# A change to a kernel

A Trainium2 kernel in raw Bass. Each change is traced through the code before it is run; then its result is given, and at the end why.

## The inputs

From the reference program:

~~~python
kernel_name = 'mk_rec_standalone_d1_rec_r8_2bf238'
_drawn_inputs = setup_inputs
def setup_inputs(seed: int=0):
    np.random.seed(seed)
    _w = jnp.asarray
    def _rec_inputs():
        import jax
        import jax.numpy as jnp
        _rk = jax.random.key(seed)
        r_behavior_emb = -0.000161372 + 0.999968 * jax.random.normal(jax.random.fold_in(_rk, 1), (512, 200, 128), jnp.float32)
        r_candidate_emb = 0.00222621 + 0.99962 * jax.random.normal(jax.random.fold_in(_rk, 2), (512, 128), jnp.float32)
        return (r_behavior_emb, r_candidate_emb)
    r_behavior_emb, r_candidate_emb = _rec_inputs()
    def _L0_rec_setup():
        import jax, jax.numpy as jnp
        import numpy as np
        B, S, E = (512, 200, 128)
        ATT_H, MLP_H = (128, 256)
        def _glorot(key, shape):
            fan_in, fan_out = (shape[0], shape[1])
            lim = np.sqrt(6.0 / (fan_in + fan_out)).astype(np.float32)
            return jax.random.uniform(key, shape, jnp.float32, -lim, lim)
        key = jax.random.key(seed)
        ks = jax.random.split(key, 10)
        return {'behavior_emb': jax.random.normal(ks[0], (B, S, E), jnp.float32), 'candidate_emb': jax.random.normal(ks[1], (B, E), jnp.float32), 'fc1_w': _glorot(ks[2], (2 * E, ATT_H)), 'fc1_b': jnp.zeros((ATT_H,), jnp.float32), 'fc2_w': _glorot(ks[3], (ATT_H, 1)), 'fc2_b': jnp.zeros((1,), jnp.float32), 'mlp1_w': _glorot(ks[4], (2 * E, MLP_H)), 'mlp1_b': jnp.zeros((MLP_H,), jnp.float32), 'mlp2_w': _glorot(ks[5], (MLP_H, 1)), 'mlp2_b': jnp.zeros((1,), jnp.float32)}
    _L0_rec_all = _L0_rec_setup()
    _L0_rec_in = {k: v for k, v in _L0_rec_all.items() if k in ('fc1_w', 'fc1_b', 'fc2_w', 'fc2_b', 'mlp1_w', 'mlp1_b', 'mlp2_w', 'mlp2_b')}
    del _L0_rec_all
    return {'r_behavior_emb': r_behavior_emb, 'r_candidate_emb': r_candidate_emb, 'L0_rec_fc1_w': _L0_rec_in['fc1_w'], 'L0_rec_fc1_b': _L0_rec_in['fc1_b'], 'L0_rec_fc2_w': _L0_rec_in['fc2_w'], 'L0_rec_fc2_b': _L0_rec_in['fc2_b'], 'L0_rec_mlp1_w': _L0_rec_in['mlp1_w'], 'L0_rec_mlp1_b': _L0_rec_in['mlp1_b'], 'L0_rec_mlp2_w': _L0_rec_in['mlp2_w'], 'L0_rec_mlp2_b': _L0_rec_in['mlp2_b']}
def setup_inputs(seed=0):
    import zlib
    import numpy as np
    out = dict(_drawn_inputs(seed))
    spreads = {'L0_rec_fc1_b': (0.0, 0.8), 'L0_rec_mlp1_b': (0.0, 0.1)}
    factors = {}
    for name, (base, spread) in spreads.items():
        noise = np.random.default_rng([zlib.crc32(name.encode()), seed]).standard_normal(out[name].shape)
        drawn = base * np.exp(spread * noise) if base else spread * noise
        out[name] = jnp.asarray(drawn.astype(out[name].dtype))
    for name, factor in factors.items():
        out[name] = (out[name] * factor).astype(out[name].dtype)
    return out
~~~

## The kernel

This version passes the check below.

~~~python
from contextlib import ExitStack
import concourse.bass as bass
from concourse import mybir
F32 = mybir.dt.float32
F32R = mybir.dt.float32r
ALU = mybir.AluOpType
ACT = mybir.ActivationFunctionType
AX = mybir.AxisListType
P = 128
PARTS = 8
ROWS = P // PARTS
Q = 32
GROUPS = P // Q
HALF = GROUPS // 2
EACH = Q // PARTS
TILES = 25
WIDTH = TILES * Q
BANK = 512
RUN = (TILES + 1) // 2
X_BUFS = 4
XT_BUFS = 4
Z_BUFS = 3
Z_SHORT = (6, 14)
PHASE_AT = 1
WARM_UP = 7
TAIL = 4
FIRST_COLS = {"ident": P, "row_mask": 3 * ROWS, "fold": Q, "row_first": ROWS, "own_row": EACH, "same_row": P,
              "w_b": P, "w_c": P, "b1": 1, "f2": 1, "b2": 1}
LATER_COLS = {"w_mlp": 4 * P, "b_mlp": 2, "w_out": 2, "b_out": 1}
def rotation(n, short):
    count = X_BUFS * GROUPS
    slots = list(range(n))
    for g in range(n, 2 * count):
        by_age = sorted(range(n), key=lambda b: max(i for i, used in enumerate(slots) if used == b))
        slots.append(by_age[1 if g % count in short else 0])
    assert slots[:count] == slots[count:]
    used = [next(d for d in range(1, count) if slots[count + g - d] == slots[g]) for g in range(count)]
    return slots[:count], used
Z_SLOTS, Z_BACK = rotation(Z_BUFS, Z_SHORT)
def attention_pooling_kernel(nc, behavior, behavior_t, candidate, first, later, out):
    B, S, E = behavior.shape
    H = P
    assert E == P and S == PARTS * TILES
    CHUNKS = B // ROWS
    NB = B // P
    assert CHUNKS % X_BUFS == 0 and X_BUFS == XT_BUFS == GROUPS == 4
    PART_CHUNKS = [(0, CHUNKS - TAIL), (CHUNKS - TAIL, CHUNKS)]
    CAND_PARTS = [(0, 1), (1, NB)]
    behavior_v = behavior.rearrange("(c r) (a t) e -> c (r a) (t e)", r=ROWS, a=PARTS)
    with ExitStack() as ctx:
        def sb(name, shape, dt=F32):
            return ctx.enter_context(nc.sbuf_tensor(name, shape, dt))
        def sem(name):
            return ctx.enter_context(nc.semaphore(name))
        x = [sb(f"x{i}", [P, TILES * E]) for i in range(X_BUFS)]
        xt = [sb(f"xt{i}", [P, GROUPS, WIDTH]) for i in range(XT_BUFS)]
        xh = [sb(f"xh{i}", [P, WIDTH], F32R) for i in range(GROUPS)]
        xl = [sb(f"xl{i}", [P, WIDTH], F32R) for i in range(GROUPS)]
        hidden = [sb(f"hidden{i}", [P, GROUPS, TILES, Q]) for i in range(2)]
        scores = [sb(f"scores{i}", [P, RUN * Q]) for i in range(2)]
        part_max = sb("part_max", [P, Q])
        part_max_t = sb("part_max_t", [P, Q])
        row_max_t = sb("row_max_t", [P, EACH])
        row_max = sb("row_max", [P, Q])
        exp_bias = [sb(f"exp_bias{i}", [P, 1]) for i in range(2)]
        weights = [sb(f"weights{i}", [P, TILES]) for i in range(2)]
        weights_by_row = [sb(f"weights_by_row{i}", [P, TILES, 2 * ROWS]) for i in range(2)]
        weight_sums = sb("weight_sums", [P, CHUNKS, 2])
        pooled4 = sb("pooled4", [P, P])
        pooled_t = sb("pooled_t", [P, B])
        cand = sb("cand", [P, NB, E])
        cand_t = sb("cand_t", [P, B])
        first_sb = sb("first_sb", [P, sum(FIRST_COLS.values())])
        later_sb = sb("later_sb", [P, sum(LATER_COLS.values())])
        def part_of(tile, cols, name):
            names = list(cols)
            at = sum(cols[n] for n in names[:names.index(name)])
            return tile[:, at:at + cols[name]]
        ident, row_mask, fold, row_first, own_row, same_row, w_b, w_c, b1, f2, b2 = (
            part_of(first_sb, FIRST_COLS, n) for n in FIRST_COLS)
        w_mlp, b_mlp, w_out, b_out = (part_of(later_sb, LATER_COLS, n) for n in LATER_COLS)
        w_mlp = w_mlp.rearrange("p (n h) -> p n h", n=2)
        pair_half = [slice(0, ROWS), slice(ROWS, 2 * ROWS)]
        row_mask = row_mask[:, ROWS:2 * ROWS]
        w_hi = sb("w_hi", [P, H], F32R)
        w_lo = sb("w_lo", [P, H], F32R)
        zeros = sb("zeros", [P, Q])
        f2_col = sb("f2_col", [P, Q])
        ones = sb("ones", [P, P])
        neg_bias = sb("neg_bias", [P, B])
        bias = sb("bias", [P, B])
        neg_f2 = sb("neg_f2", [P, 1])
        bias_f2 = sb("bias_f2", [P, B])
        shift_sel = sb("shift_sel", [P, CHUNKS, EACH])
        shift = sb("shift", [P, CHUNKS])
        sums = sb("sums", [P, CHUNKS])
        inv_sums = sb("inv_sums", [P, CHUNKS])
        inv_sel = sb("inv_sel", [P, CHUNKS, ROWS])
        pooled_n = sb("pooled_n", [P, B])
        z_all = sb("z_all", [P, 2, B])
        logit = sb("logit", [P, 2, B // GROUPS])
        quarter = [(b - a) * ROWS // GROUPS for a, b in PART_CHUNKS]
        z_ps = [ctx.enter_context(nc.psum_tensor(f"z_ps{i}", [P, 2 * BANK], F32)) for i in range(Z_BUFS)]
        s_ps = ctx.enter_context(nc.psum_tensor("s_ps", [P, BANK], F32))
        u_ps = ctx.enter_context(nc.psum_tensor("u_ps", [P, BANK], F32))
        end_z = [z_ps[Z_SLOTS[(X_BUFS - 1) * GROUPS + g]] for g in (1, 2, 3)]
        assert len({Z_SLOTS[(X_BUFS - 1) * GROUPS + g] for g in (1, 2, 3)}) == 3
        mlp_ps = [[end_z[0][:, 0:BANK], end_z[0][:, BANK:2 * BANK]], [s_ps[:, :], u_ps[:, :]]]
        inverse_ps = [end_z[1][:, 0:BANK], end_z[1][:, BANK:2 * BANK]]
        last_pair_ps = end_z[2][:, 0:BANK]
        logit_ps = end_z[2][:, BANK:2 * BANK]
        xt_piece = [sem(f"xt_piece{i}") for i in range(GROUPS - 1)]
        xt_loaded = [sem(f"xt_loaded{i}") for i in range(XT_BUFS)]
        x_loaded = [sem(f"x_loaded{i}") for i in range(X_BUFS)]
        first_loaded = sem("first_loaded")
        cand_loaded = [sem(f"cand_loaded{i}") for i in range(2)]
        later_loaded = sem("later_loaded")
        ones_made = sem("ones_made")
        f2_col_made = sem("f2_col_made")
        part_max_cleared = sem("part_max_cleared")
        w_hi_made = sem("w_hi_made")
        w_lo_made = sem("w_lo_made")
        cand_t_done = sem("cand_t_done")
        cand_t_copied = sem("cand_t_copied")
        bias_done = sem("bias_done")
        setup_step = sem("setup_step")
        neg_f2_made = sem("neg_f2_made")
        bias_f2_made = sem("bias_f2_made")
        bias_made = sem("bias_made")
        shift_done = sem("shift_done")
        shift_made = sem("shift_made")
        xh_made = sem("xh_made")
        xl_made = sem("xl_made")
        z_done = sem("z_done")
        hidden_made = sem("hidden_made")
        relu_made = sem("relu_made")
        scores_done = sem("scores_done")
        softmax_step = sem("softmax_step")
        weights_made = sem("weights_made")
        rows_cleared = sem("rows_cleared")
        masked = sem("masked")
        last_masked = sem("last_masked")
        warm = sem("warm")
        pooled_done = sem("pooled_done")
        pooled4_copied = sem("pooled4_copied")
        pooled_t_done = sem("pooled_t_done")
        u_free = sem("u_free")
        mlp_step = sem("mlp_step")
        row_sums_done = sem("row_sums_done")
        inv_done = sem("inv_done")
        z_all_done = sem("z_all_done")
        z_all_relu = sem("z_all_relu")
        logit_done = sem("logit_done")
        logit_made = sem("logit_made")
        stored = sem("stored")
        SOFTMAX_STEPS = 6
        FIRST = 3
        LAST = CHUNKS - 1
        def periods(body):
            def run(eng):
                for c in range(FIRST):
                    body(c, c % X_BUFS, c)
                with eng.Fori(0, (CHUNKS - FIRST - 1) // X_BUFS) as turn:
                    for j in range(FIRST, FIRST + X_BUFS):
                        body(turn * X_BUFS + j, j % X_BUFS, FIRST)
                body(LAST, LAST % X_BUFS, LAST)
            return run
        def loads(c, q):
            return (c + (X_BUFS - q)) * (16 // X_BUFS)
        def z_view(q, g):
            return z_ps[Z_SLOTS[q * GROUPS + g]]
        def score_runs(buf):
            return scores[buf][:, :].rearrange("p (t r) -> p r t", r=Q)[:, 0:2, :]
        block = ctx.enter_context(nc.Block())
        @block.sync
        def _(sp):
            candidate_v = candidate.rearrange("(n p) e -> p n e", p=P)
            arrivals = [*xt_piece, xt_loaded[0]]
            for g, arrived in enumerate(arrivals):
                sp.dma_start(xt[0][:, g, :], behavior_t[0, :, g, :]).then_inc(arrived, 16)
                if g in (0, 1):
                    a, b = CAND_PARTS[g]
                    sp.dma_start(cand[:, a:b, :], candidate_v[:, a:b, :]).then_inc(cand_loaded[g], 16)
            def load_transposed(c, buf):
                if buf is None:
                    buf = c
                else:
                    sp.wait_ge(xl_made, (c + (1 - XT_BUFS)) * GROUPS)
                sp.dma_start(xt[buf][:, :, :], behavior_t[c, :, :, :]).then_inc(xt_loaded[buf], 16)
            def load(c, buf):
                if buf is None:
                    buf = c
                else:
                    sp.wait_ge(pooled_done, c + (1 - X_BUFS))
                sp.dma_start(x[buf][:, :], behavior_v[c, :, :]).then_inc(x_loaded[buf], 16)
            load_transposed(1, None)
            for c in range(2, X_BUFS):
                load_transposed(c, None)
                load(c - 2, None)
            sp.dma_start(later_sb[:, :], later).then_inc(later_loaded, 16)
            for c in range(X_BUFS, 2 * X_BUFS):
                load_transposed(c, c - X_BUFS)
                load(c - 2, None if c - 2 < X_BUFS else c - 2 - X_BUFS)
            with sp.Fori(0, CHUNKS // X_BUFS - 2) as turn:
                for j in range(X_BUFS):
                    c = turn * X_BUFS + (2 * X_BUFS + j)
                    load_transposed(c, j)
                    load(c - 2, (j + 2) % X_BUFS)
            load(LAST - 1, X_BUFS - 2)
            load(LAST, X_BUFS - 1)
            for part, (a, b) in enumerate(PART_CHUNKS):
                sp.wait_ge(logit_made, part + 1)
                sp.dma_start(out[a * ROWS:b * ROWS].rearrange("(g n) -> g n", g=GROUPS),
                             logit[0:P:Q, part, 0:quarter[part]]).then_inc(stored, 16)
            sp.wait_ge(stored, 2 * 16)
        @block.gpsimd
        def _(pool):
            nc.gpsimd.memset(ones[:, :], 1.0).then_inc(ones_made, 1)
            for buf in range(2):
                nc.gpsimd.memset(weights_by_row[buf][:, :, :], 0.0).then_inc(rows_cleared, 1)
            pool.wait_ge(rows_cleared, 2)
            pool.wait_ge(first_loaded, 16)
            def mask_weights(c, buf, early):
                pool.wait_ge(weights_made, c * 2 + 2)
                if not early:
                    pool.wait_ge(pooled_done, c - 1)
                nc.gpsimd.tensor_tensor(
                    weights_by_row[buf][:, :, pair_half[buf]],
                    weights[buf][:, :].unsqueeze(2).to_broadcast([P, TILES, ROWS]),
                    row_mask.unsqueeze(1).to_broadcast([P, TILES, ROWS]), ALU.mult).then_inc(masked, 1)
            for c in range(3):
                mask_weights(c, c % 2, c < 2)
            with pool.Fori(0, (CHUNKS - 4) // 2) as turn:
                for j in range(3, 5):
                    mask_weights(turn * 2 + j, j % 2, False)
        @block.scalar
        def _(act):
            act.dma_start(first_sb[:, :], first).then_inc(first_loaded, 16)
            act.wait_ge(setup_step, 1)
            nc.scalar.copy(part_max[:, :], zeros[:, :]).then_inc(part_max_cleared, 1)
            act.wait_ge(first_loaded, 16)
            nc.scalar.copy(w_hi[:, :], w_b).then_inc(w_hi_made, 1)
            nc.scalar.mul(neg_f2[:, :], f2, -1.0).then_inc(neg_f2_made, 1)
            def copy_candidates(part):
                a, b = CAND_PARTS[part]
                act.wait_ge(cand_t_done, part + 1)
                nc.scalar.copy(cand_t[:, a * P:b * P], s_ps[:, a * P:b * P]).then_inc(cand_t_copied, 1)
            def high_half(c, q, g, loaded, early):
                if loaded is not None:
                    act.wait_ge(loaded[0], loaded[1])
                if not early:
                    act.wait_ge(z_done, c * GROUPS + (g + 1 - GROUPS))
                nc.scalar.copy(xh[g][:, :], xt[q][:, g, :]).then_inc(xh_made, 1)
            def exponents(c, buf, early):
                act.wait_ge(softmax_step, c * SOFTMAX_STEPS + SOFTMAX_STEPS)
                if not early:
                    act.wait_ge(masked, c - 1)
                runs = score_runs(buf)
                nc.scalar.activation(weights[buf][:, 0:RUN], runs[:, 1, :], ACT.Exp, bias=exp_bias[buf][:, :],
                                     accum_out=weight_sums[:, c, 0:1]).then_inc(weights_made, 1)
                nc.scalar.activation(weights[buf][:, RUN:TILES], runs[:, 0, 2 * RUN - TILES:RUN], ACT.Exp,
                                     bias=exp_bias[buf][:, :],
                                     accum_out=weight_sums[:, c, 1:2]).then_inc(weights_made, 1)
            def copy_pooled4(c, bank):
                act.wait_ge(pooled_done, c + 1)
                nc.scalar.copy(pooled4[:, :], bank[:, 0:P]).then_inc(pooled4_copied, 2)
            def copy_pooled_t(c, bank):
                act.wait_ge(pooled_t_done, c + 1)
                nc.scalar.copy(pooled_t[:, bass.ds((c - 1) * ROWS, 2 * ROWS)],
                               bank[:, P:P + 2 * ROWS]).then_inc(u_free, 2)
            def bias_times_f2():
                act.wait_ge(setup_step, 3)
                act.wait_ge(neg_f2_made, 1)
                nc.scalar.mul(bias_f2[:, :], neg_bias[:, :], neg_f2[:, :]).then_inc(bias_f2_made, 1)
            def positive_bias(part):
                a, b = (n * P for n in CAND_PARTS[part])
                act.wait_ge(setup_step, part + 2)
                nc.scalar.mul(bias[:, a:b], neg_bias[:, a:b], -1.0).then_inc(bias_made, 1)
            def biased_relu(c, q, g, phase):
                act.wait_ge(z_done, c * GROUPS + (g + 1))
                if phase <= 1 and g == 1:
                    act.wait_ge(bias_made, 1 + phase)
                if phase >= 2 and g == 1:
                    act.wait_ge(scores_done, c - 1)
                z = z_view(q, g)[:, 0:WIDTH].rearrange("p (t r) -> p t r", r=Q)
                for b in range(EACH):
                    mine = slice(b * PARTS, (b + 1) * PARTS)
                    op = nc.scalar.activation(hidden[q % 2][:, g, :, mine], z[:, :, mine], ACT.Relu,
                                              bias=bias[:, bass.ds(c * ROWS + g * EACH + b, 1)])
                op.then_inc(relu_made, 1)
            def relu(part, m):
                a, b = PART_CHUNKS[part]
                act.wait_ge(z_all_done, 2 * part + m + 1)
                nc.scalar.activation(z_all[:, m, a * ROWS:b * ROWS], mlp_ps[part][m][:, 0:(b - a) * ROWS], ACT.Relu,
                                     bias=b_mlp[:, m:m + 1]).then_inc(z_all_relu, 1)
            high_half(0, 0, 0, (xt_piece[0], 16), True)
            copy_candidates(0)
            high_half(0, 0, 1, (xt_piece[1], 16), True)
            high_half(0, 0, 2, (xt_piece[2], 16), True)
            copy_candidates(1)
            high_half(0, 0, 3, (xt_loaded[0], 16), True)
            def period(c, q, phase):
                nq = (q + 1) % X_BUFS
                def next_half(g):
                    if phase != LAST:
                        arrived = (xt_loaded[nq], loads(c + 1, nq)) if g == 0 else None
                        high_half(c + 1, nq, g, arrived, False)
                if phase == 0:
                    positive_bias(0)
                    biased_relu(c, q, 1, phase)
                    bias_times_f2()
                    positive_bias(1)
                    biased_relu(c, q, 3, phase)
                    for g in range(GROUPS):
                        next_half(g)
                    return
                flush = phase >= 2 and (q - 2) % 2 == 1
                next_half(0)
                biased_relu(c, q, 1, phase)
                next_half(1)
                if flush:
                    copy_pooled4(c - 2, u_ps)
                exponents(c - 1, (q + 1) % 2, phase <= 2)
                next_half(2)
                biased_relu(c, q, 3, phase)
                if flush:
                    copy_pooled_t(c - 2, u_ps)
                next_half(3)
            periods(period)(act)
            exponents(LAST, LAST % 2, False)
            copy_pooled4(LAST, last_pair_ps)
            relu(0, 0)
            copy_pooled_t(LAST, last_pair_ps)
            relu(0, 1)
            relu(1, 0)
            relu(1, 1)
        @block.vector
        def _(dve):
            nc.vector.memset(zeros[:, :], 0.0).then_inc(setup_step, 1)
            dve.wait_ge(first_loaded, 16)
            dve.wait_ge(setup_step, 1)
            nc.vector.tensor_copy(f2_col[:, 2:Q], zeros[:, 2:Q]).then_inc(f2_col_made, 1)
            nc.vector.tensor_copy(f2_col[:, 0:2], f2.to_broadcast([P, 2])).then_inc(f2_col_made, 1)
            dve.wait_ge(w_hi_made, 1)
            nc.vector.tensor_tensor(w_lo[:, :], w_b, w_hi[:, :].bitcast(F32), ALU.subtract).then_inc(w_lo_made, 1)
            def negative_bias(part):
                a, b = (n * P for n in CAND_PARTS[part])
                dve.wait_ge(bias_done, part + 1)
                nc.vector.tensor_scalar(neg_bias[:, a:b], u_ps[:, a:b], b1, -1.0,
                                        ALU.add, ALU.mult).then_inc(setup_step, 1)
            def shifts():
                dve.wait_ge(shift_done, 1)
                nc.vector.tensor_tensor(shift_sel[:, :, :],
                                        u_ps[:, 0:CHUNKS * EACH].rearrange("p (c r) -> p c r", r=EACH),
                                        own_row.unsqueeze(1).to_broadcast([P, CHUNKS, EACH]), ALU.mult).then_inc(u_free, 1)
                dve.wait_ge(u_free, 1)
                nc.vector.reduce_sum(shift[:, :], shift_sel[:, :, :], axis=AX.X).then_inc(setup_step, 1)
                dve.wait_ge(setup_step, 4)
                nc.vector.tensor_scalar(shift[:, :], shift[:, :], b2, None, ALU.add).then_inc(shift_made, 1)
            def low_half(c, q, g):
                dve.wait_ge(xh_made, c * GROUPS + (g + 1))
                nc.vector.tensor_tensor(xl[g][:, :], xt[q][:, g, :], xh[g][:, :].bitcast(F32),
                                        ALU.subtract).then_inc(xl_made, 1)
            def biased_max(c, q, g, early):
                dve.wait_ge(z_done, c * GROUPS + (g + 1))
                if g == 0 and not early:
                    dve.wait_ge(scores_done, c - 1)
                z = z_view(q, g)[:, 0:WIDTH].rearrange("p (t b s) -> p t b s", b=EACH, s=PARTS)
                nb = neg_bias[:, bass.ds(c * ROWS + g * EACH, EACH)].unsqueeze(1).unsqueeze(3)
                nc.vector.tensor_tensor(
                    hidden[q % 2][:, g, :, :].rearrange("p t (b s) -> p t b s", s=PARTS), z,
                    nb.to_broadcast([P, TILES, EACH, PARTS]), ALU.max).then_inc(hidden_made, 1)
            def softmax(c, buf, step, early):
                done = c * SOFTMAX_STEPS + step
                if step == 0:
                    dve.wait_ge(scores_done, c + 1)
                    if not early:
                        dve.wait_ge(weights_made, c * 2 - 2)
                    op = nc.vector.transpose(scores[buf][:, :], s_ps[:, 0:RUN * Q])
                else:
                    dve.wait_ge(softmax_step, done)
                if step == 1:
                    if early:
                        dve.wait_ge(part_max_cleared, 1)
                    op = nc.vector.tensor_reduce(part_max[:, 0:1], score_runs(buf), axis=AX.XY, op=ALU.max)
                if step == 2:
                    op = nc.vector.transpose(part_max_t[:, :], part_max[:, :])
                if step == 3:
                    op = nc.vector.tensor_reduce(row_max_t[:, :],
                                                 part_max_t[:, :].rearrange("p (b s) -> p b s", s=PARTS),
                                                 axis=AX.X, op=ALU.max)
                if step == 4:
                    op = nc.vector.transpose(row_max[:, :].rearrange("p (b s) -> p b s", s=PARTS),
                                             row_max_t[:, :].unsqueeze(2).to_broadcast([P, EACH, PARTS]))
                if step == 5:
                    own = shift[:, bass.ds(c, 1)]
                    op = nc.vector.scalar_tensor_tensor(exp_bias[buf][:, :], row_max[:, 0:1], own, own,
                                                        ALU.add, ALU.subtract, reverse1=True)
                op.then_inc(softmax_step, 1)
            def inverses(part, step):
                a, b = PART_CHUNKS[part]
                row_sums = inverse_ps[part]
                if step == 0:
                    dve.wait_ge(weights_made, 2 * b)
                    op = nc.vector.tensor_tensor(sums[:, a:b], weight_sums[:, a:b, 0], weight_sums[:, a:b, 1], ALU.add)
                if step == 1:
                    dve.wait_ge(row_sums_done, part + 1)
                    op = nc.vector.reciprocal(inv_sums[:, a:b], row_sums[:, 0:b - a])
                if step == 2:
                    dve.wait_ge(mlp_step, 4 * part + 2)
                    op = nc.vector.tensor_tensor(
                        inv_sel[:, a:b, :], inv_sums[:, a:b].unsqueeze(2).to_broadcast([P, b - a, ROWS]),
                        row_first.unsqueeze(1).to_broadcast([P, b - a, ROWS]), ALU.mult)
                op.then_inc(mlp_step, 1)
            def normalise(part):
                a, b = PART_CHUNKS[part]
                inv = inverse_ps[part]
                dve.wait_ge(inv_done, part + 1)
                dve.wait_ge(u_free, b + 1)
                nc.vector.tensor_tensor(pooled_n[:, a * ROWS:b * ROWS], inv[:, 0:(b - a) * ROWS],
                                        pooled_t[:, a * ROWS:b * ROWS], ALU.mult).then_inc(mlp_step, 1)
            low_half(0, 0, 0)
            low_half(0, 0, 1)
            negative_bias(0)
            low_half(0, 0, 2)
            dve.wait_ge(setup_step, 2)
            def period(c, q, phase):
                nq = (q + 1) % X_BUFS
                biased_max(c, q, 0, phase < 2)
                low_half(c, q, 3)
                if phase == 0:
                    negative_bias(1)
                if phase != LAST:
                    low_half(c + 1, nq, 0)
                if phase >= 1:
                    for n in range(SOFTMAX_STEPS):
                        softmax(c - 1, (q + 1) % 2, n, phase <= 2)
                if phase != LAST:
                    low_half(c + 1, nq, 1)
                biased_max(c, q, 2, phase < 2)
                if phase == 0:
                    shifts()
                if phase != LAST:
                    low_half(c + 1, nq, 2)
                if phase == LAST:
                    inverses(0, 0)
            periods(period)(dve)
            inverses(0, 1)
            inverses(0, 2)
            for n in range(SOFTMAX_STEPS):
                softmax(LAST, LAST % 2, n, False)
            normalise(0)
            def mask_last(run):
                a, b = [0, RUN, TILES][run:run + 2]
                buf = LAST % 2
                dve.wait_ge(weights_made, 2 * LAST + 1 + run)
                if run == 0:
                    dve.wait_ge(pooled_done, LAST - 1)
                nc.vector.tensor_tensor(
                    weights_by_row[buf][:, a:b, pair_half[buf]],
                    weights[buf][:, a:b].unsqueeze(2).to_broadcast([P, b - a, ROWS]),
                    row_mask.unsqueeze(1).to_broadcast([P, b - a, ROWS]), ALU.mult).then_inc(last_masked, 1)
            mask_last(0)
            mask_last(1)
            for n in range(3):
                inverses(1, n)
            normalise(1)
            for part in range(2):
                dve.wait_ge(logit_done, part + 1)
                nc.vector.tensor_scalar(logit[:, part, 0:quarter[part]], logit_ps[:, 0:quarter[part]], b_out, None,
                                        ALU.add).then_inc(logit_made, 1)
        @block.tensor
        def _(pe):
            def banks_read(c, g):
                pe.wait_ge(relu_made if g % 2 else hidden_made, c * HALF + (g // 2 + 1))
            def products(c, q, g, early):
                z = z_view(q, g)
                halves = [(0, BANK), (BANK, WIDTH)]
                pe.wait_ge(xh_made, c * GROUPS + (g + 1))
                if not early:
                    banks_read(c, g - Z_BACK[q * GROUPS + g])
                for a, b in halves:
                    nc.tensor.matmul(z[:, a:b], w_hi[:, :], xh[g][:, a:b], start=True, stop=False)
                    nc.tensor.matmul(z[:, a:b], w_lo[:, :], xh[g][:, a:b], start=False, stop=False)
                pe.wait_ge(xl_made, c * GROUPS + (g + 1))
                for a, b in halves:
                    op = nc.tensor.matmul(z[:, a:b], w_hi[:, :], xl[g][:, a:b], start=False, stop=True)
                op.then_inc(z_done, 1)
            def score(c, buf, early):
                if early:
                    pe.wait_ge(f2_col_made, 2)
                pe.wait_ge(hidden_made, c * HALF + HALF)
                pe.wait_ge(relu_made, c * HALF + HALF)
                if not early:
                    pe.wait_ge(softmax_step, c * SOFTMAX_STEPS - (SOFTMAX_STEPS - 1))
                for rows, t, n in [(Q, 0, RUN), (1, RUN, TILES - RUN)]:
                    for g in range(GROUPS):
                        op = nc.tensor.matmul(
                            s_ps[g * Q:g * Q + rows, (RUN - n) * Q:RUN * Q].rearrange("p (t s) -> p t s", s=Q),
                            f2_col[:, 0:rows], hidden[buf][:, g, t:t + n, :],
                            start=True, stop=True, tile_position=(0, g * Q))
                op.then_inc(scores_done, 1)
            def sum_tiles(c, q, bank, a, b):
                buf = q % 2
                for t in range(a, b):
                    g = t % GROUPS
                    op = nc.tensor.matmul(bank[g * Q:(g + 1) * Q, 0:P], weights_by_row[buf][:, t, :],
                                          x[q][:, t * E:(t + 1) * E], start=buf == 0 and t < GROUPS,
                                          stop=buf == 1 and t >= TILES - GROUPS, tile_position=(0, g * Q))
                return op
            def weighted_sum(c, q):
                pe.wait_ge(x_loaded[q], loads(c, q))
                pe.wait_ge(masked, c + 1)
                if q % 2 == 0:
                    pe.wait_ge(u_free, c + 1)
                sum_tiles(c, q, u_ps, 0, TILES).then_inc(pooled_done, 1)
            def weighted_sum_alone(c):
                q = c % X_BUFS
                pe.wait_ge(x_loaded[q], loads(c, q))
                if q % 2 == 0:
                    pe.wait_ge(masked, c + 1)
                    pe.wait_ge(relu_made, CHUNKS * HALF)
                    sum_tiles(c, q, last_pair_ps, 0, TILES).then_inc(pooled_done, 1)
                else:
                    pe.wait_ge(last_masked, 1)
                    sum_tiles(c, q, last_pair_ps, 0, RUN)
                    pe.wait_ge(last_masked, 2)
                    sum_tiles(c, q, last_pair_ps, RUN, TILES).then_inc(pooled_done, 1)
            def transpose_sums(c, bank):
                pe.wait_ge(pooled4_copied, c + 1)
                nc.tensor.matmul(bank[:, P:P + 2 * ROWS], pooled4[:, :], fold, start=True,
                                 stop=True).then_inc(pooled_t_done, 2)
            def shift_sums():
                pe.wait_ge(bias_f2_made, 1)
                for g in range(GROUPS):
                    op = nc.tensor.matmul(
                        u_ps[g * Q:(g + 1) * Q, 0:CHUNKS * EACH].rearrange("p (c r) -> p c r", r=EACH), ones[:, 0:Q],
                        bias_f2[:, :].rearrange("p (c r) -> p c r", r=ROWS)[:, :, g * EACH:(g + 1) * EACH],
                        start=True, stop=True, tile_position=(0, g * Q))
                op.then_inc(shift_done, 1)
            def row_sums(part):
                a, b = PART_CHUNKS[part]
                pe.wait_ge(mlp_step, 4 * part + 1)
                nc.tensor.matmul(inverse_ps[part][:, 0:b - a], same_row, sums[:, a:b],
                                 start=True, stop=True).then_inc(row_sums_done, 1)
            def spread_inverses(part):
                a, b = PART_CHUNKS[part]
                pe.wait_ge(mlp_step, 4 * part + 3)
                nc.tensor.matmul(inverse_ps[part][:, 0:(b - a) * ROWS], ones[:, :],
                                 inv_sel[:, a:b, :].rearrange("p c r -> p (c r)"),
                                 start=True, stop=True).then_inc(inv_done, 1)
            def mlp_candidates(part, m):
                a, b = (n * ROWS for n in PART_CHUNKS[part])
                if part == 0 and m == 0:
                    pe.wait_ge(later_loaded, 16)
                    pe.wait_ge(relu_made, LAST * HALF + 1)
                if part == 1 and m == 0:
                    pe.wait_ge(softmax_step, LAST * SOFTMAX_STEPS + 1)
                if part == 1 and m == 1:
                    pe.wait_ge(u_free, LAST)
                nc.tensor.matmul(mlp_ps[part][m][:, 0:b - a], w_mlp[:, 1, m * P:(m + 1) * P], cand_t[:, a:b],
                                 start=True, stop=False)
            def mlp_pooled(part, m):
                a, b = (n * ROWS for n in PART_CHUNKS[part])
                pe.wait_ge(mlp_step, 4 * part + 4)
                nc.tensor.matmul(mlp_ps[part][m][:, 0:b - a], w_mlp[:, 0, m * P:(m + 1) * P], pooled_n[:, a:b],
                                 start=False, stop=True).then_inc(z_all_done, 1)
            def logits(part):
                if part == 1:
                    pe.wait_ge(logit_made, 1)
                for m in range(2):
                    pe.wait_ge(z_all_relu, 2 * part + m + 1)
                    for g in range(GROUPS):
                        op = nc.tensor.matmul(logit_ps[g * Q:g * Q + 1, 0:quarter[part]], w_out[:, m:m + 1],
                                              z_all[:, m, bass.ds(PART_CHUNKS[part][0] * ROWS + g * quarter[part],
                                                                  quarter[part])],
                                              start=(m == 0), stop=(m == 1), tile_position=(0, g * Q))
                op.then_inc(logit_done, 1)
            def transpose_candidates(part):
                a, b = CAND_PARTS[part]
                pe.wait_ge(cand_loaded[part], 16)
                for n in range(a, b):
                    op = nc.tensor.transpose(s_ps[:, n * P:(n + 1) * P], cand[:, n, :], ident)
                op.then_inc(cand_t_done, 1)
            def bias_products(part):
                a, b = (n * P for n in CAND_PARTS[part])
                pe.wait_ge(cand_t_copied, part + 1)
                if part > 0:
                    pe.wait_ge(setup_step, 2)
                nc.tensor.matmul(u_ps[:, a:b], w_c, cand_t[:, a:b], start=True, stop=True).then_inc(bias_done, 1)
            pe.wait_ge(ones_made, 1)
            for n in range(WARM_UP):
                op = nc.tensor.matmul(z_ps[0][:, 0:P], ones[:, :], ones[:, :], start=True, stop=True)
            op.then_inc(warm, 1)
            pe.wait_ge(first_loaded, 16)
            transpose_candidates(0)
            bias_products(0)
            pe.wait_ge(w_lo_made, 1)
            def period(c, q, phase):
                for g in range(GROUPS):
                    products(c, q, g, phase == 0 and g < Z_BUFS)
                    if phase == 0 and g == 0:
                        transpose_candidates(1)
                        bias_products(1)
                    if phase == 0 and g == 2:
                        shift_sums()
                    if g == PHASE_AT and phase >= 1:
                        score(c - 1, (q + 1) % 2, phase == 1)
                    if g == PHASE_AT and phase >= 2:
                        weighted_sum(c - 2, (q + 2) % X_BUFS)
                    if g == GROUPS - 1 and phase >= 2 and (q - 2) % 2 == 1:
                        transpose_sums(c - 2, u_ps)
            periods(period)(pe)
            score(LAST, LAST % 2, False)
            row_sums(0)
            mlp_candidates(0, 0)
            mlp_candidates(0, 1)
            spread_inverses(0)
            weighted_sum_alone(LAST - 1)
            mlp_candidates(1, 0)
            mlp_candidates(1, 1)
            weighted_sum_alone(LAST)
            row_sums(1)
            mlp_pooled(0, 0)
            transpose_sums(LAST, last_pair_ps)
            spread_inverses(1)
            mlp_pooled(0, 1)
            for m in range(2):
                mlp_pooled(1, m)
            logits(0)
            logits(1)
def layout_constants():
    import numpy as np
    p = np.arange(P)[:, None]
    rows = np.arange(ROWS)[None, :]
    row_mask = p // PARTS == rows
    zeros = np.zeros_like(row_mask)
    each = [p == p.T, np.concatenate([zeros, row_mask, zeros], axis=1), p % Q == np.arange(Q)[None, :],
            row_mask & (p % PARTS == 0), (p // Q % 2 == 0) & (p % Q // PARTS == np.arange(EACH)[None, :]),
            p // PARTS == p.T // PARTS]
    return [m.astype(np.float32) for m in each]
def transposed_chunks(x):
    B, S, E = x.shape
    x = x.reshape(B // ROWS, GROUPS, EACH, PARTS, TILES, E)
    return x.transpose(0, 5, 1, 4, 2, 3).reshape(B // ROWS, E, GROUPS, WIDTH)
def kernel(r_behavior_emb, r_candidate_emb, L0_rec_fc1_w, L0_rec_fc1_b, L0_rec_fc2_w, L0_rec_fc2_b,
           L0_rec_mlp1_w, L0_rec_mlp1_b, L0_rec_mlp2_w, L0_rec_mlp2_b):
    import numpy as np
    import concourse.bacc as bacc
    from concourse.bass_utils import run_bass_kernel_spmd
    def column(v):
        v = np.asarray(v).reshape(-1)
        return np.broadcast_to(v, (P, 1)) if v.size == 1 else v.reshape(-1, P).T
    fc1_w, mlp1_w = np.asarray(L0_rec_fc1_w), np.asarray(L0_rec_mlp1_w)
    first = np.concatenate([*layout_constants(), fc1_w[:P], fc1_w[P:], column(L0_rec_fc1_b),
                            column(L0_rec_fc2_w), column(L0_rec_fc2_b)], axis=1)
    later = np.concatenate([mlp1_w[:P], mlp1_w[P:], column(L0_rec_mlp1_b), column(L0_rec_mlp2_w),
                            column(L0_rec_mlp2_b)], axis=1)
    arrays = {"behavior": r_behavior_emb, "behavior_t": transposed_chunks(np.asarray(r_behavior_emb)),
              "candidate": r_candidate_emb, "first": first, "later": later}
    arrays = {f"in_{name}": np.ascontiguousarray(a) for name, a in arrays.items()}
    nc = bacc.Bacc("TRN2", target_bir_lowering=False, num_devices=1)
    args = [nc.dram_tensor(name, a.shape, mybir.dt.from_np(a.dtype), kind="ExternalInput").ap()
            for name, a in arrays.items()]
    args.append(nc.dram_tensor("out_logit", (r_behavior_emb.shape[0],), F32, kind="ExternalOutput").ap())
    attention_pooling_kernel(nc, *args)
    r = run_bass_kernel_spmd(nc, [arrays], core_ids=[0])
    return r.results[0]["out_logit"]
~~~

## The check

Each version is built for the chip and then run in the instruction-level simulator with its race detector on. The run must end, and the outputs must be finite and agree with the reference within bounds. A version can fail by a data race, a semaphore race, a deadlock, NaN or inf, wrong values, a read of memory that it has not written, or a refusal by the build. The simulator fills memory that was never written with NaN and refuses most reads of bytes that still belong to an earlier tile.

## Change 1, to the kernel above

~~~diff
--- before.py
+++ after.py
@@ -22,7 +22,7 @@
 Z_BUFS = 3
 Z_SHORT = (6, 14)
 PHASE_AT = 1
-WARM_UP = 7
+WARM_UP = 10
 TAIL = 4
 FIRST_COLS = {"ident": P, "row_mask": 3 * ROWS, "fold": Q, "row_first": ROWS, "own_row": EACH, "same_row": P,
               "w_b": P, "w_c": P, "b1": 1, "f2": 1, "b2": 1}
@@ -588,13 +588,18 @@
                 if part > 0:
                     pe.wait_ge(setup_step, 2)
                 nc.tensor.matmul(u_ps[:, a:b], w_c, cand_t[:, a:b], start=True, stop=True).then_inc(bias_done, 1)
+            def keep_busy(bank, n):
+                for _ in range(n):
+                    nc.tensor.matmul(bank[:, 0:P], ones[:, :], ones[:, :], start=True, stop=True)
             pe.wait_ge(ones_made, 1)
             for n in range(WARM_UP):
                 op = nc.tensor.matmul(z_ps[0][:, 0:P], ones[:, :], ones[:, :], start=True, stop=True)
             op.then_inc(warm, 1)
             pe.wait_ge(first_loaded, 16)
             transpose_candidates(0)
+            keep_busy(u_ps, 2)
             bias_products(0)
+            keep_busy(s_ps, 2)
             pe.wait_ge(w_lo_made, 1)
             def period(c, q, phase):
                 for g in range(GROUPS):
@@ -602,8 +607,13 @@
                     if phase == 0 and g == 0:
                         transpose_candidates(1)
                         bias_products(1)
+                        keep_busy(s_ps, 4)
                     if phase == 0 and g == 2:
                         shift_sums()
+                    if phase == 0 and g == GROUPS - 1:
+                        keep_busy(s_ps, 10)
+                    if phase == 1 and g == 0:
+                        keep_busy(s_ps, 3)
                     if g == PHASE_AT and phase >= 1:
                         score(c - 1, (q + 1) % 2, phase == 1)
                     if g == PHASE_AT and phase >= 2:
~~~

### Trace

1. The diff, in order.
- `WARM_UP` 7 to 10: three more matmuls into `z_ps[0][:, 0:P]`.
- New `keep_busy(bank, n)`: n matmuls `ones` x `ones` into `bank[:, 0:P]`, start and stop both True, no wait and no increment.
- Before the periods: two into `u_ps` before `bias_products(0)`, two into `s_ps` after it.
- Period 0, g=0: four into `s_ps` after `bias_products(1)`.
- Period 0, g=3: ten into `s_ps`.
- Period 1, g=0: three into `s_ps`.
No semaphore, shape or allocation changes.

2. Operands. `ones` is [128, 128] fp32 in SBUF, written by gpsimd's memset with `ones_made` +1. PE executes `pe.wait_ge(ones_made, 1)` ahead of every added matmul. The output is 128 fp32 columns, 512 bytes inside one 2 KiB bank. `s_ps` and `u_ps` are single-bank tensors. Operand and output placement are legal for TensorE, and every value is the finite number 128.

3. `WARM_UP`. The last of ten still carries `warm` +1, which nothing waits on. The next writer of `z_ps[0]` is `products(0,0,0)`, slot `Z_SLOTS[0]` = 0, on the same engine and opening each half with start=True. Its readers wait on `z_done`, which comes later. Closed.

4. Do the two `u_ps` matmuls meet a reader? Prior PE work is `transpose_candidates(0)` into `s_ps` columns 0:128. Then ACT's `copy_candidates(0)` may read `s_ps` at the same time, but `u_ps` is another bank. The first `u_ps` reader is DVE's `negative_bias(0)`, waiting `bias_done` >= 1. That increment belongs to the matmul `bias_products(0)`, issued after both fillers; the Trainium skill's TensorE page states that matmuls start and complete in program order. The real product has start=True over columns 0:128, so 128s do not survive.

5. Do the two `s_ps` matmuls overwrite candidates before ACT copies them? `bias_products(0)` contains `pe.wait_ge(cand_t_copied, 1)`, and only the `nc.scalar.copy` from `s_ps[:, 0:P]` supplies value 1. The fillers are after it, so the read has completed. ACT's second copy reads 128:512 only after `cand_t_done` = 2, signalled by the last transpose of part 1, which follows the fillers on PE. Thus the bank is not shared in time.

6. Could filler bits disturb `transpose_candidates(1)`? It writes columns 128:512 while fillers set bits in 0:128 and clear the rest of the bank. A cleared bit means overwrite, so even a transpose without a start would be right there. No open accumulation group sits in the bank.

7. Period 0, g=0, four fillers. `bias_products(1)` waits `cand_t_copied` >= 2, reached after ACT copied columns 128:512, and `setup_step` >= 2. At that value both copies out of `s_ps` are finished. DVE may be reading `u_ps` in `negative_bias(1)`, but that is another bank.

8. Period 0, g=3, ten fillers. Between them and step 7 come products g=1,2,3 and `shift_sums`, whose output is `u_ps`. DVE's `shifts()` may read `u_ps`; ACT and DVE may read the z banks. Does anything read `s_ps`? DVE's only reader is the transpose in `softmax`, first behind `scores_done` >= 1. The score for chunk 0 is not issued yet. Closed.

9. Period 1, g=0, three fillers come after `products(1,1,0)`; `score(0,0,True)` follows at g=1. `scores_done` is still 0, so DVE is held. The score writes columns 0:416 on rows g*32 to g*32+31 with start=True, then row g*32, columns 32:416, again start=True. DVE reads 0:416 on all 128 partitions, all overwritten. Columns 416:512 are not read. The score has K=128, so its row tile matches the fillers', leaving no two-row-tile collision.

10. Do the fillers repeat in later trips? `periods` passes phase 0, 1, 2, then 3 in the Fori, then 31. The conditions name 0 and 1 only. In a middle trip such as c=15 no filler runs, where a write to `s_ps` would have raced with softmax. The last period likewise has none.

11. Deadlock: fillers wait on nothing, and all are followed by the former waits in unchanged order. Counts `z_done`, `scores_done`, `cand_t_done` and `bias_done` are unchanged. Inside `keep_busy` the name `_` is local, and the outer `op` is untouched by it.

12. Forecast. The riskiest access is the first `s_ps` filler pair, which destroys transposed candidates; `cand_t_copied` >= 1 inside `bias_products(0)` closes it. The period 1 filler is closed by standing before the first `scores_done`. No fault is found, and a pass is expected.

Verdict before the run: it passes the check (chance of passing: 96 in 100).

### Result

The version passed the check. It also gave the right result on a Trainium2 chip.

## Why change 1 passed

A near version failed with a data race:

~~~text
PsumBankConflict: PSUM bank conflict (core 0): DVE READ(z_ps0) and the earlier PE WRITE(z_ps0) both use PSUM bank 1, partitions 0-31, and nothing orders them: the earlier instruction is PE instruction #29 and engine DVE is only synchronized with PE instructions through #22.
Prior Instruction I-1270 :  PE Matmult out=[dt.float32@z_ps0_set+896:[[1024, 128], [1, 128]]] in=[dt.float32@ones_set:[[128, 128], [1, 128]], dt.float32@ones_set:[[128, 128], [1, 128]]] start_tensor_calc=True stop_tensor_calc=True tile_size=(128, 128) tile_position=(0, 0) 
[cut]
~~~

From that version to this one:

~~~diff
--- before.py
+++ after.py
@@ -589,7 +589,7 @@
                     pe.wait_ge(setup_step, 2)
                 nc.tensor.matmul(u_ps[:, a:b], w_c, cand_t[:, a:b], start=True, stop=True).then_inc(bias_done, 1)
-            def keep_busy(n):
+            def keep_busy(bank, n):
                 for _ in range(n):
-                    nc.tensor.matmul(z_ps[0][:, 2 * BANK - P:2 * BANK], ones[:, :], ones[:, :], start=True, stop=True)
+                    nc.tensor.matmul(bank[:, 0:P], ones[:, :], ones[:, :], start=True, stop=True)
             pe.wait_ge(ones_made, 1)
             for n in range(WARM_UP):
@@ -598,7 +598,7 @@
             pe.wait_ge(first_loaded, 16)
             transpose_candidates(0)
-            keep_busy(2)
+            keep_busy(u_ps, 2)
             bias_products(0)
-            keep_busy(2)
+            keep_busy(s_ps, 2)
             pe.wait_ge(w_lo_made, 1)
             def period(c, q, phase):
@@ -607,13 +607,12 @@
                     if phase == 0 and g == 0:
                         transpose_candidates(1)
-                        keep_busy(4)
                         bias_products(1)
-                        keep_busy(2)
+                        keep_busy(s_ps, 4)
                     if phase == 0 and g == 2:
                         shift_sums()
                     if phase == 0 and g == GROUPS - 1:
-                        keep_busy(10)
+                        keep_busy(s_ps, 10)
                     if phase == 1 and g == 0:
-                        keep_busy(3)
+                        keep_busy(s_ps, 3)
                     if g == PHASE_AT and phase >= 1:
                         score(c - 1, (q + 1) % 2, phase == 1)
~~~

The fillers are safe because each lands in a bank that no other engine is reading then. The tightest places are in `s_ps`. ACT copies the candidates out of it, and `pe.wait_ge(cand_t_copied, part + 1)` inside `bias_products` stands before the first two fillers and before the group of four. The ten and the three come before `score(0, 0, True)`, so DVE's softmax still waits for `scores_done`. The two `u_ps` fillers precede `bias_done`, and the product overwrites columns 0:128.

The near version wrote columns 896:1024 of `z_ps[0]`. Those lie past `WIDTH` = 800 but in bank 1, which also holds z columns 512:800. Counting PE matmuls: 10 warm-up, 1 transpose, 2 fillers, 1 bias product, 2 fillers and 6 products make #22, which raises `z_done` to 1. Three transposes and `keep_busy(4)` end at #29. The DVE read is therefore likely `biased_max(0, 0, 0, ...)`, released at #22 and unordered with #29. The rule, from the message and the skill's PSUM page: two engines must be ordered per bank and quadrant, even on disjoint columns.

The trace in hindsight. The forecast was right. Steps 5 and 7 decided it: `cand_t_copied` at 1 and then 2 puts ACT's reads of `s_ps` before the fillers. Steps 8 and 9 cover the ten and the three, since `scores_done` is still 0. Step 9's score columns recount to 0:416 and 32:416. Step 10's remark that a filler at c=15 would race with softmax is not run. The pass settles the doubts about `u_ps` and `s_ps` sharing for this kernel, and the chip run separately gave the right result. No step rested on left-out lines.

To carry over. When dummy matmuls are added to keep TensorE busy, check for each call that every other engine's reads of that whole PSUM bank are already waited for or not yet released. Columns outside the live data give no protection.
